# A change to a kernel

A Trainium2 kernel in Tile for eight cores. Each change is traced through the code before it is run; then its result is given, and at the end why.

## The inputs

From the reference program:

~~~python
kernel_name = 'mk_decoder_preln_d1_seqx_r4_7b2e3e'
~~~

The reference program's inputs, by name, type and shape, before any split over the cores:

~~~text
x: bfloat16 [4, 512, 512]
ctx_512: bfloat16 [4, 1601, 128]
L0_attn_wq: bfloat16 [512, 512]
L0_attn_bq: bfloat16 [512]
L0_attn_wk: bfloat16 [512, 512]
L0_attn_bk: bfloat16 [512]
L0_attn_wv: bfloat16 [512, 512]
L0_attn_bv: bfloat16 [512]
L0_attn_wo: bfloat16 [512, 512]
L0_attn_bo: bfloat16 [512]
L0_xattn_Wq: bfloat16 [512, 512]
L0_xattn_Wkv_expand: bfloat16 [1024, 128]
L0_xattn_Wout: bfloat16 [512, 512]
L0_ffn_proj1: bfloat16 [2048, 512]
L0_ffn_proj1_bias: bfloat16 [2048]
L0_ffn_proj2: bfloat16 [512, 2048]
L0_ffn_proj2_bias: bfloat16 [512]
L0_ffn_gate_w: bfloat16 [512, 8]
~~~

## The kernel

This version passes the check below.

~~~python
from contextlib import ExitStack
import concourse.bass as bass
from concourse import mybir
from concourse.libnrt import PhysicalAddress
from concourse.replica_groups import get_dma_mask_from_physical, logical_to_physical_core_id
BF = mybir.dt.bfloat16
F32 = mybir.dt.float32
I32 = mybir.dt.int32
AF = mybir.ActivationFunctionType
ALU = mybir.AluOpType
AX = mybir.AxisListType
ET = mybir.EngineType
P = 128
H = 16
SCALE = 1.0 / (32.0 ** 0.5)
EPS = 1e-5
RZ_LO, RZ_HI = 1e-28, 1e28
NEG = -3e38
F, L = 1, 0
CHIP = [list(range(8))]
def input_shard_spec():
    return {
        "x": (("core_a", "core_b"), None, None),
        "ctx_512": (("core_a", "core_b"), None, None),
    }
def kernel(tc, ins, outs):
    nc = tc.nc
    out = outs[0]
    x, ctx = ins["x"], ins["ctx_512"]
    with ExitStack() as es:
        wp = es.enter_context(tc.tile_pool(name="w", bufs=1))
        sb = es.enter_context(tc.tile_pool(name="sb", bufs=2))
        attn_scope = es.enter_context(ExitStack())
        ap = attn_scope.enter_context(tc.tile_pool(name="ap", bufs=1))
        early_scope = es.enter_context(ExitStack())
        wa = early_scope.enter_context(tc.tile_pool(name="wa", bufs=1))
        ps_s = es.enter_context(tc.tile_pool(name="ps_s", bufs=3, space=bass.MemoryType.PSUM))
        ps_p = es.enter_context(tc.tile_pool(name="ps_p", bufs=2, space=bass.MemoryType.PSUM))
        def pp(shape=(P, 512), dt=F32):
            return ps_p.tile(list(shape), dt, name="pp")
        def ss(shape=(P, 2, 512), dt=F32):
            return ps_s.tile(list(shape), dt, name="ss")
        xv = x[0].rearrange("(t i p) d -> i t p d", p=2, t=2)
        xin = [wa.tile([P, 2, 512], BF, name=f"xin{t}") for t in range(2)]
        for t in (F, L):
            nc.sync.dma_start(out=xin[t][:, 0, :], in_=xv[:, t, 0])
            nc.scalar.dma_start(out=xin[t][:, 1, :], in_=xv[:, t, 1])
        def wT(pool, name, src, rows, cols):
            t = pool.tile([P, cols // P, rows], BF, name=name)
            nc.sync.dma_start_transpose(out=t[:], in_=src)
            return t
        def colbias16(name, src, n):
            b16 = wp.tile([P, n // P], BF, name=name)
            with nc.allow_non_contiguous_dma(reason="small bias"):
                nc.sync.dma_start(out=b16[:], in_=src.rearrange("(m p) -> p m", p=P))
            return b16
        def rowbias(name, src, n=512):
            b16 = wp.tile([P, n], BF, name=name)
            nc.sync.dma_start(out=b16[:], in_=src.unsqueeze(0).to_broadcast([P, n]))
            return b16
        ctxT = wT(wp, "ctxT", ctx[0, 0:512, :], 512, 128)
        wkvT = wT(wp, "wkvT", ins["L0_xattn_Wkv_expand"][:, :], 1024, 128)
        pid_s = nc.sync.partition_id()
        lo_s = nc.sync.snap((pid_s % 2) * 256)
        hi_s = nc.sync.snap(((pid_s + 1) % 2) * 256)
        mine_s, theirs_s = bass.ds(lo_s, 256), bass.ds(hi_s, 256)
        wkT = wT(wa, "wkT", ins["L0_attn_wk"][mine_s, :], 256, 512)
        wqT = wT(wa, "wqT", ins["L0_attn_wq"][mine_s, :], 256, 512)
        bq = colbias16("bq", ins["L0_attn_bq"][mine_s], 256)
        wvT = wT(wa, "wvT", ins["L0_attn_wv"][mine_s, :], 256, 512)
        bv = rowbias("bv", ins["L0_attn_bv"][mine_s], 256)
        bo = rowbias("bo", ins["L0_attn_bo"][:])
        woT = wp.tile([P, 4, 512], BF, name="woT")
        for i, half in enumerate((mine_s, theirs_s)):
            nc.sync.dma_start_transpose(out=woT[:, 2 * i:2 * i + 2, :], in_=ins["L0_attn_wo"][:, half])
        w2qT = wT(wp, "w2qT", ins["L0_xattn_Wq"][:, :], 512, 512)
        p1b16 = colbias16("p1b16", ins["L0_ffn_proj1_bias"][:], 2048)
        p2b = rowbias("p2b", ins["L0_ffn_proj2_bias"][:])
        def late_loads():
            return (wT(wp, "w2oT", ins["L0_xattn_Wout"][:, :], 512, 512),
                    wT(wp, "p1T", ins["L0_ffn_proj1"][:, :], 2048, 512),
                    wT(wp, "p2T", ins["L0_ffn_proj2"][:, :], 512, 2048))
        pid_v = nc.vector.partition_id()
        par_v, par_v1 = nc.vector.snap(pid_v % 2), nc.vector.snap((pid_v + 1) % 2)
        par_g = nc.gpsimd.snap(nc.gpsimd.partition_id() % 2)
        onesf = wp.tile([P, P], F32, name="onesf")
        nc.vector.memset(onesf[:], 1.0)
        mhalf = wp.tile([P, 1], F32, name="mhalf")
        nc.vector.memset(mhalf[:], -0.5)
        warm = wp.tile([P, 1], F32, name="warm")
        nc.scalar.activation(warm[:], onesf[:, 0:1], AF.Exp)
        ident = wp.tile([P, P], BF, name="ident")
        nc.gpsimd.affine_select(out=ident[:], in_=onesf[:], pattern=[[-1, P]], base=0, channel_multiplier=1,
                                compare_op=ALU.is_equal, fill=0.0)
        vaug = wp.tile([P, 4, H // 2, 33], BF, name="vaug")
        v2aug = wp.tile([P, 4, H, 33], BF, name="v2aug")
        nc.vector.memset(vaug[:, :, :, 32:33], 1.0)
        nc.vector.memset(v2aug[:, :, :, 32:33], 1.0)
        onesb = wp.tile([P, 1], BF, name="onesb")
        nc.vector.memset(onesb[:], 1.0)
        zero = wp.tile([P, 512], BF, name="zero")
        nc.gpsimd.memset(zero[:], 0.0)
        junk = pp()
        masks = wp.tile([P, 2, 64], BF, name="masks")
        rzs = wp.tile([P, 64], F32, name="rzs")
        for p_ in range(2):
            nc.gpsimd.affine_select(out=masks[:, p_, :], in_=onesf[:, 0:64], pattern=[[2, 64]], base=p_,
                                    channel_multiplier=-1, compare_op=ALU.is_ge, fill=0.0)
        m2 = wp.tile([P, 2, 64], BF, name="m2")
        for a in range(2):
            nc.gpsimd.tensor_copy(m2[:, a, :], masks[:, bass.ds(par_g, 1), :].rearrange("p o f -> p (o f)"))
        def ln_stats(src, tag, bufs=2):
            st = sb.tile([P, 6], F32, name="st" + tag, bufs=bufs)
            nc.vector.bn_stats(out=st[:], in_=src)
            mv = sb.tile([P, 2], F32, name="mv" + tag, bufs=bufs)
            nc.vector.bn_aggr(out=mv[:], in_=st[:])
            ve = sb.tile([P, 1], F32, name="ve" + tag, bufs=bufs)
            nc.vector.tensor_scalar(ve[:], mv[:, 1:2], EPS, None, op0=ALU.add)
            rs = sb.tile([P, 1], F32, name="rs" + tag, bufs=bufs)
            nc.gpsimd.tensor_tensor(rs[:], ve[:], mhalf[:], op=ALU.pow)
            return mv, rs
        def keep_warm(ps, n):
            for _ in range(n):
                nc.tensor.matmul(ps, zero[:, 0:P], zero[:], start=True, stop=True, skip_group_check=True)
        def ln_first(srcs_):
            mk = lambda shape, dt, nm: [sb.tile(shape, dt, name=nm, bufs=4) for _ in range(4)]
            st, mv = mk([P, 6], F32, "sta"), mk([P, 2], F32, "mva")
            ve, rs, nb = mk([P, 1], F32, "vea"), mk([P, 1], F32, "rsa"), mk([P, 1], F32, "nba")
            h = mk([P, 512], BF, "ha")
            def aggr(ii):
                for i in ii:
                    nc.vector.bn_aggr(out=mv[i][:], in_=st[i][:])
                for i in ii:
                    nc.vector.tensor_scalar(ve[i][:], mv[i][:, 1:2], EPS, None, op0=ALU.add)
                    nc.gpsimd.tensor_tensor(rs[i][:], ve[i][:], mhalf[:], op=ALU.pow)
            def scale_act(i):
                nc.vector.tensor_scalar(nb[i][:], mv[i][:, 0:1], rs[i][:], -1.0, op0=ALU.mult, op1=ALU.mult)
                nc.scalar.activation(h[i][:], srcs_[i], AF.Identity, bias=nb[i][:], scale=rs[i][:])
            nc.vector.bn_stats(out=st[0][:], in_=srcs_[0])
            nc.vector.bn_stats(out=st[1][:], in_=srcs_[1])
            aggr((0, 1))
            nc.vector.bn_stats(out=st[2][:], in_=srcs_[2])
            scale_act(0)
            nc.vector.bn_stats(out=st[3][:], in_=srcs_[3])
            scale_act(1)
            aggr((2, 3))
            for i in (2, 3):
                nc.vector.tensor_scalar(h[i][:], srcs_[i], mv[i][:, 0:1], rs[i][:], op0=ALU.subtract, op1=ALU.mult)
            return h, rs
        def ln_apply(src, stats, tag, bufs=2):
            mv, rs = stats
            h = sb.tile([P, 512], BF, name="h" + tag, bufs=bufs)
            nc.vector.tensor_scalar(h[:], src, mv[:, 0:1], rs[:], op0=ALU.subtract, op1=ALU.mult)
            return h
        def h_transpose(h, dstT, evac):
            pt = pp((P, 4, P), BF)
            for k in range(4):
                nc.tensor.transpose(pt[:, k, :], h[:, k * P:(k + 1) * P], ident[:])
            if evac is None:
                return lambda: nc.vector.tensor_copy(dstT, pt[:])
            if evac == "act":
                nc.scalar.copy(dstT, pt[:])
            else:
                nc.vector.tensor_copy(dstT, pt[:])
        def ln(src, tag):
            return ln_apply(src, ln_stats(src, tag), tag)
        hAB = [wp.tile([P, 2, 4, P], BF, name=f"hAB{t}") for t in range(2)]
        kT = wp.tile([P, 2, 512], BF, name="kT")
        k2T = wp.tile([P, 4, 512], BF, name="k2T")
        qT = [wp.tile([P, 2, 2, P], BF, name=f"qT{t}") for t in range(2)]
        ob = [wp.tile([P, 256], BF, name=f"ob{t}") for t in range(2)]
        sendx = [wp.tile([P, 264], BF, name=f"sendx{t}") for t in range(2)]
        recvx = [wp.tile([P, 264], BF, name=f"recvx{t}") for t in range(2)]
        rzp = wp.tile([P, 2, 8], F32, name="rzp")
        q2T = [wp.tile([P, 4, P], BF, name=f"q2T{t}") for t in range(2)]
        xown = [wp.tile([P, 512], BF, name=f"xown{t}") for t in range(2)]
        x2 = [wp.tile([P, 512], F32, name=f"x2_{t}") for t in range(2)]
        x2hl = [wp.tile([P, 2, 512], BF, name=f"x2hl{t}") for t in range(2)]
        x3b = [wp.tile([P, 512], F32, name=f"x3b{t}") for t in range(2)]
        gT = [wp.tile([P, 16, P], BF, name=f"gT{t}") for t in range(2)]
        p1b = wp.tile([P, 16], F32, name="p1b")
        pieces = [(F, 0, 512), (L, 0, 256), (L, 256, 256)]
        mine = [wp.tile([P, n], BF, name=f"mine{i}") for i, (t, c0, n) in enumerate(pieces)]
        every = [wp.tile([P, 8, n], BF, name=f"every{i}") for i, (t, c0, n) in enumerate(pieces)]
        def hj(j):
            return hAB[j // 2][:, j % 2]
        def bcol(b):
            return b[:].unsqueeze(2).to_broadcast([P, 4, P])
        def proj_T(w, rhs, dst, bias, evac="dve", big=False, warm=0):
            ps = ss((P, 4, P)) if big else pp((P, 4, P))
            keep_warm(ps[:].rearrange("p a b -> p (a b)"), warm)
            for m in range(4):
                for k in range(4):
                    nc.tensor.matmul(ps[:, m, :], w[:, k, m * P:(m + 1) * P], rhs[:, k, :], start=k == 0, stop=k == 3)
            if bias is not None:
                nc.vector.tensor_tensor(dst, ps[:], bcol(bias), op=ALU.add)
            elif evac == "act":
                nc.scalar.copy(dst, ps[:])
            else:
                nc.vector.tensor_copy(dst, ps[:])
        def proj_k_half(ps, g, t):
            for k in range(4):
                nc.tensor.matmul(ps[:, 2 * t:2 * t + 2, :], wkT[:, k, g * P:(g + 1) * P], hAB[t][:, :, k, :],
                                 start=k == 0, stop=k == 3, skip_group_check=True)
        def proj_k_out(ps, g):
            src = ps[:].rearrange("p j q -> p (j q)")
            if g == 0:
                nc.scalar.copy(kT[:, g, :], src)
            else:
                nc.vector.tensor_copy(kT[:, g, :], src)
        def proj_q(t, g):
            ps = pp((P, 2 * P))
            for k in range(4):
                nc.tensor.matmul(ps[:], wqT[:, k, g * P:(g + 1) * P], hAB[t][:, :, k, :], start=k == 0, stop=k == 3)
            def evac():
                for p_, slot in enumerate((par_v, par_v1)):
                    dst = qT[t][:, g, bass.ds(slot, 1), :].rearrange("p o q -> p (o q)")
                    nc.vector.tensor_scalar(dst, ps[:, p_ * P:(p_ + 1) * P], bqf[:, g:g + 1], None, op0=ALU.add)
            return evac
        def proj_v(j):
            ps = pp((P, 256))
            for k in range(4):
                nc.tensor.matmul(ps[:], hj(j)[:, k, :], wvT[:, k, :], start=k == 0, stop=k == 3)
            return lambda: nc.vector.tensor_tensor(vaug[:, j, :, 0:32], ps[:].rearrange("p (h d) -> p h d", d=32),
                                                   bv[:].rearrange("p (h d) -> p h d", d=32), op=ALU.add)
        def k2(m):
            ps = pp()
            nc.tensor.matmul(ps[:], wkvT[:, 0, m * P:(m + 1) * P], ctxT[:, 0, :], start=True, stop=True)
            return lambda: nc.vector.tensor_copy(k2T[:, m, :], ps[:])
        def k2_pair(a):
            ps = ss()
            for i in range(2):
                m = 2 * a + i
                nc.tensor.matmul(ps[:, i, :], wkvT[:, 0, m * P:(m + 1) * P], ctxT[:, 0, :], start=True, stop=True)
            return lambda: nc.scalar.copy(k2T[:, 2 * a:2 * a + 2, :], ps[:])
        def v2_pair(a):
            ps = ss()
            for i in range(2):
                t = 2 * a + i
                nc.tensor.matmul(ps[:, i, :], ctxT[:, 0, t * P:(t + 1) * P], wkvT[:, 0, 512:1024], start=True, stop=True)
            return lambda: nc.scalar.copy(v2aug[:, 2 * a:2 * a + 2, :, 0:32], ps[:].rearrange("p t (h d) -> p t h d", d=32))
        def v2(t, copy=nc.vector.tensor_copy):
            ps = pp()
            nc.tensor.matmul(ps[:], ctxT[:, 0, t * P:(t + 1) * P], wkvT[:, 0, 512:1024], start=True, stop=True)
            return lambda: copy(v2aug[:, t, :, 0:32], ps[:].rearrange("p (h d) -> p h d", d=32))
        SELF = [(j, 0, j * P, P) for j in range(4)]
        CROSS = [[(1, 64, 0, 64), (0, 0, 64, P)],
                 [(3, 64, 0, 64), (2, 0, 64, P), (0, 0, 192, P), (1, 0, 320, P)]]
        PVORD = [[1, 0], [3, 2, 0, 1]]
        def scores(g, qT_, kT_, blocks, dst, off):
            tiles = [ss(), ss()]
            width = blocks[-1][2] + blocks[-1][3]
            for (j, q0, c0, w) in blocks:
                for h in range(4):
                    nc.tensor.matmul(tiles[h // 2][:, h % 2, c0:c0 + w], kT_[32 * h:32 * h + 32, g, j * P:(j + 1) * P],
                                     qT_[32 * h:32 * h + 32, g, q0:q0 + w], start=True, stop=True, skip_group_check=True)
            for a in range(2):
                nc.scalar.activation(dst[:, 2 * a:2 * a + 2, off:off + width], tiles[a][:, :, 0:width], AF.Exp, scale=SCALE)
        def s_self(t, sl, g):
            pT = ap.tile([P, 4, 512], BF, name="pT", bufs=8)
            scores(g, qT[t][:, :, sl, :], kT, SELF, pT, 0)
            return pT
        def s_cross(t, g):
            dst = pT2[t][g]
            scores(g, q2T[t], k2T, CROSS[t], dst, 64)
            return dst
        def mask(t, *gs):
            for g in gs:
                dst = pT2[t][g]
                mb = m2[:].rearrange("p a f -> p (a f)").unsqueeze(1).to_broadcast([P, 4, P])
                nc.vector.tensor_tensor(dst[:, :, 64:192], dst[:, :, 64:192], mb, op=ALU.mult)
        def pv_mm(gs, pts, v_, order, warm=0):
            bank = pp()
            keep_warm(bank[:], warm)
            ps = bank[:, 0:132 * len(gs)].rearrange("p (h d) -> p h d", d=33)
            n = len(order)
            for gi, g in enumerate(gs):
                for h in range(4):
                    for i, j in enumerate(order):
                        nc.tensor.matmul(ps[:, 4 * gi + h, :], pts[gi][:, h, i * P:(i + 1) * P],
                                         v_[:, j, 4 * g + h, :], start=i == 0, stop=i == n - 1)
            return ps
        def pv_out(ps, rz, dst):
            nc.vector.reciprocal(rz, ps[:, :, 32])
            nc.vector.tensor_tensor(dst.rearrange("p (h d) -> p h d", d=32), ps[:, :, 0:32],
                                    rz.unsqueeze(2).to_broadcast([P, ps.shape[1], 32]), op=ALU.mult)
        def o_transpose(chunks):
            pt = pp((P, 4, P), BF)
            for k in range(4):
                nc.tensor.transpose(pt[:, k, :], chunks[k], ident[:])
            oT = sb.tile([P, 4, P], BF, name="oT")
            return oT, lambda: nc.vector.tensor_copy(oT[:], pt[:])
        def chunks_of(*tiles):
            return [tl[:, k * P:(k + 1) * P] for tl in tiles for k in range(4 // len(tiles))]
        def o_proj(oT, w, res, dst, warm=0):
            ps = pp()
            keep_warm(ps[:], warm)
            for k in range(4):
                nc.tensor.matmul(ps[:], oT[:, k, :], w[:, k, :], start=k == 0, stop=k == 3)
            nc.vector.tensor_tensor(dst[:], ps[:], res[:], op=ALU.add)
        def x2_split(t):
            nc.gpsimd.tensor_copy(x2hl[t][:, 0, :], x2[t][:])
            nc.gpsimd.tensor_tensor(x2hl[t][:, 1, :], x2[t][:], x2hl[t][:, 0, :], op=ALU.subtract)
        def o2_res(t, warm=0):
            ps = pp()
            keep_warm(ps[:], warm)
            for i in range(2):
                nc.tensor.matmul(ps[:], ident[:], x2hl[t][:, i, :], start=i == 0, stop=False)
            return ps
        def x3_out(t, ps):
            nc.vector.tensor_copy(x3[t][:], ps[:])
        def res_mm(t, big):
            ps = ss((P, 512)) if big else pp()
            nc.tensor.matmul(ps[:], ident[:], xown[t][:], start=True, stop=False)
            nc.tensor.matmul(ps[:], ident[:], bo[:], start=False, stop=False)
            return ps
        def o_mm(ps, oT, w, between=None):
            for k in range(4):
                if k == 2 and between is not None:
                    between()
                nc.tensor.matmul(ps[:], oT[:, k, :], w[:, k, :], start=False, stop=k == 3)
        def ffn_up(t, h3T_, q0, q1, ps0=None):
            for quad in range(q0, q1):
                ps = ps0 if ps0 is not None else ss((P, 4, P))
                for mm in range(4):
                    m = 4 * quad + mm
                    for k in range(4):
                        nc.tensor.matmul(ps[:, mm, :], p1T[:, k, m * P:(m + 1) * P], h3T_[:, k, :], start=k == 0, stop=k == 3)
                for mm in range(4):
                    m = 4 * quad + mm
                    nc.scalar.activation(gT[t][:, m, :], ps[:, mm, :], AF.Gelu, bias=p1b[:, m:m + 1])
        def ffn_down(t, c0, n, between=None):
            ps = ss((P, n))
            for k in range(16):
                if k == 12 and between is not None:
                    between()
                nc.tensor.matmul(ps[:], gT[t][:, k, :], p2T[:, k, c0:c0 + n], start=k == 0, stop=k == 15)
            return ps
        bqf = wp.tile([P, 2], F32, name="bqf")
        S4 = [0, 1, 2, 3]
        with tc.manual_schedule(engines={ET.PE, ET.DVE, ET.Activation, ET.Pool}):
            for i in range(12):
                nc.tensor.matmul(junk[:], zero[:, 0:P], zero[:], start=True, stop=True)
            TOK = [2 * F, 2 * F + 1, 2 * L, 2 * L + 1]
            srcs = [xin[j // 2][:, j % 2, :] for j in TOK]
            hs, rs = ln_first(srcs)
            for r in recvx:
                nc.gpsimd.tensor_copy(r[:, 0:1], rs[3][:])
            k2_out = []
            for i, (j, evac) in enumerate(zip(TOK, ("act", "act", "act", "dve"))):
                h_transpose(hs[i], hj(j), evac)
                if i < 2:
                    k2_out.append(k2_pair(i))
            nc.vector.tensor_copy(bqf[:], bq[:])
            for e in k2_out:
                e()
        ob2 = [sb.tile([P, 512], BF, name="ob2") for _ in range(2)]
        h2T = [sb.tile([P, 4, P], BF, name="h2T") for _ in range(2)]
        h3T = [sb.tile([P, 4, P], BF, name="h3T") for _ in range(2)]
        x3 = [sb.tile([P, 512], F32, name="x3") for _ in range(2)]
        pTs, c = {}, {}
        def S(t, sl, g):
            pTs[t, sl, g] = s_self(t, sl, g)
        def S2(t, g):
            c[t, g] = s_cross(t, g)
        def pv1(t, sl):
            ps = pv_mm((0, 1), [pTs[t, sl, g] for g in (0, 1)], vaug, S4)
            def evac():
                if sl:
                    pv_out(ps, rzp[:, t, :], sendx[t][:, 0:256])
                    nc.vector.tensor_copy(sendx[t][:, 256:264], rzp[:, t, :])
                else:
                    pv_out(ps, rzs[:, 8 * t:8 * t + 8], ob[t][:])
            return evac
        def pv2(t, *gs, warm=0):
            ps = pv_mm(gs, [c[t, g] for g in gs], v2aug, PVORD[t], warm)
            z, n = 16 + 16 * t + 4 * gs[0], 4 * len(gs)
            return lambda: pv_out(ps, rzs[:, z:z + n], ob2[t][:, 128 * gs[0]:128 * gs[0] + 32 * n])
        def q2_half(t, a):
            ps = pp((P, 2, P))
            for i in range(2):
                m = 2 * a + i
                for k in range(4):
                    nc.tensor.matmul(ps[:, i, :], w2qT[:, k, m * P:(m + 1) * P], h2T[t][:, k, :], start=k == 0, stop=k == 3)
            return lambda: nc.vector.tensor_copy(q2T[t][:, 2 * a:2 * a + 2, :], ps[:])
        def x2_out(t, r):
            nc.vector.tensor_copy(x2[t][:], r[:])
        MANUAL = {ET.PE, ET.DVE, ET.Activation, ET.Pool}
        def to_partner(cc, t):
            for arm in tc.SwitchCoreId([ET.Pool], n=512):
                node = arm.node_id_4
                rank = arm.logical % 8
                peer = logical_to_physical_core_id(arm.logical - rank + (rank ^ 1), node)
                me = int(arm) % 128
                pa = PhysicalAddress.from_phys(peer, node_id=node)
                cc.remote_dma(recvx[t][:], sendx[t][:], remote_sem=cc.sems[t], pid=pa.pnc, routing_id=pa.rid,
                              dma_engine_mask=get_dma_mask_from_physical(me, peer))
                cc.wait_inc(cc.sems[t], bin(get_dma_mask_from_physical(peer, me)).count("1"), acquire=[recvx[t][:]])
        with tc.collective(replica_groups=CHIP, alternate_barrier_sems=True, shared_outs=[r[:] for r in recvx], sems=2) as cc:
            with tc.manual_schedule(engines=MANUAL):
                psk = [ss((P, 4, P)) for _ in range(2)]
                proj_k_half(psk[0], 0, F)
                proj_k_half(psk[0], 0, L)
                proj_k_out(psk[0], 0)
                e = proj_q(F, 0)
                e()
                proj_k_half(psk[1], 1, F)
                proj_k_half(psk[1], 1, L)
                S(F, 1, 0)
                f = proj_q(F, 1)
                proj_k_out(psk[1], 1)
                f()
                e = proj_v(0)
                e()
                S(F, 1, 1)
                e = proj_v(1)
                e()
                e = proj_v(2)
                e()
                e = proj_v(3)
                e()
                S(F, 0, 0)
                e = proj_q(L, 0)
                e()
                e = proj_q(L, 1)
                e()
                S(F, 0, 1)
                e = pv1(F, 1)
                e()
            to_partner(cc, F)
            with tc.manual_schedule(engines=MANUAL):
                nc.gpsimd.tensor_copy(p1b[:], p1b16[:])
                for t in (F, L):
                    nc.gpsimd.tensor_copy(xown[t][:], xin[t][:, bass.ds(par_g, 1), :].rearrange("p o d -> p (o d)"))
                early_scope.close()
                cross_scope = es.enter_context(ExitStack())
                ac = cross_scope.enter_context(tc.tile_pool(name="ac", bufs=1))
                pT2 = [[ac.tile([P, 4, 256 * (t + 1)], BF, name=f"pT2_{t}_{g}") for g in range(4)] for t in range(2)]
                for t in (F, L):
                    for g in range(4):
                        nc.gpsimd.memset(pT2[t][g][:, :, 0:64], 0.0)
                S(L, 1, 0)
                e = v2(0)
                f = pv1(F, 0)
                e()
                f()
                S(L, 1, 1)
                oT, e = o_transpose(chunks_of(ob[F], recvx[F]))
                rF = res_mm(F, False)
                e()
                o_mm(rF, oT, woT, between=lambda: S(L, 0, 0))
                st = ln_stats(rF[:], "b")
                x2_out(F, rF)
                f = pv1(L, 1)
                S(L, 0, 1)
                hF = ln_apply(x2[F][:], st, "b")
                f()
                v2b = v2_pair(1)
            to_partner(cc, L)
        w2oT, p1T, p2T = late_loads()
        with tc.manual_schedule(engines=MANUAL):
            f = h_transpose(hF, h2T[F][:], None)
            f()
            x2_split(F)
            e = q2_half(F, 0)
            v2b()
            f = pv1(L, 0)
            e()
            f()
            S2(F, 0)
            e = q2_half(F, 1)
            oT, f = o_transpose(chunks_of(ob[L], recvx[L]))
            e()
            f()
            rL = res_mm(L, False)
            S2(F, 1)
            o_mm(rL, oT, woT)
            S2(F, 2)
            mask(F, 0)
            st = ln_stats(rL[:], "b")
            x2_out(L, rL)
            hL = ln_apply(x2[L][:], st, "b")
            x2_split(L)
            e = v2(1)
            S2(F, 3)
            e()
            f = h_transpose(hL, h2T[L][:], None)
            f()
            g = pv2(F, 0)
            mask(F, 1)
            e = q2_half(L, 0)
            g()
            e()
            g = pv2(F, 1)
            S2(L, 0)
            g()
            mask(F, 2)
            f = q2_half(L, 1)
            f()
            mask(F, 3)
            g = pv2(F, 2)
            S2(L, 1)
            g()
            g = pv2(F, 3)
            g()
            S2(L, 2)
            mask(L, 0)
            ps = o2_res(F)
            oT, e = o_transpose(chunks_of(ob2[F]))
            e()
            S2(L, 3)
            for k in range(4):
                nc.tensor.matmul(ps[:], oT[:, k, :], w2oT[:, k, :], start=False, stop=k == 3)
            mask(L, 1)
            mask(L, 2)
            mask(L, 3)
            st = ln_stats(ps[:], "c")
            x3_out(F, ps)
            h = ln_apply(x3[F][:], st, "c")
            nc.gpsimd.tensor_tensor(x3b[F][:], x3[F][:], p2b[:], op=ALU.add)
            up0 = ss((P, 4, P))
            keep_warm(up0[:].rearrange("p a b -> p (a b)"), 3)
            e = pv2(L, 0, 1)
            f = h_transpose(h, h3T[F][:], None)
            f()
            e()
            nc.scalar.preload_act_table(AF.Gelu)
            keep_warm(up0[:].rearrange("p a b -> p (a b)"), 1)
            ffn_up(F, h3T[F], 0, 1, up0)
            e = pv2(L, 2, 3)
            e()
            ffn_up(F, h3T[F], 1, 2)
            oT, e = o_transpose(chunks_of(ob2[L]))
            e()
            ffn_up(F, h3T[F], 2, 3)
            ps = o2_res(L)
            for k in range(4):
                nc.tensor.matmul(ps[:], oT[:, k, :], w2oT[:, k, :], start=False, stop=k == 3)
            st = ln_stats(ps[:], "c")
            x3_out(L, ps)
            ffn_up(F, h3T[F], 3, 4)
            h = ln_apply(x3[L][:], st, "c")
            nc.gpsimd.tensor_tensor(x3b[L][:], x3[L][:], p2b[:], op=ALU.add)
            nc.gpsimd.tensor_copy(every[0][:, 0, 0:1], x3b[L][:, 0:1])
            psA = ffn_down(F, 0, 512, between=lambda: h_transpose(h, h3T[L][:], "dve"))
            nc.vector.tensor_tensor(mine[0][:], psA[:], x3b[F][:], op=ALU.add)
            ffn_up(L, h3T[L], 0, 2)
            for t in range(2):
                nc.vector.tensor_copy(rzs[:, 48 + 8 * t:56 + 8 * t], recvx[t][:, 256:264])
            okt = wp.tile([P, 64], F32, name="okt")
            nc.vector.tensor_scalar(okt[:], rzs[:], RZ_LO, None, op0=ALU.is_gt)
            nc.vector.scalar_tensor_tensor(okt[:], rzs[:], RZ_HI, okt[:], op0=ALU.is_lt, op1=ALU.mult)
            okm = wp.tile([P, 1], BF, name="okm")
            nc.vector.tensor_reduce(okm[:], okt[:], axis=AX.X, op=ALU.min)
            fl = pp((P, 1))
            flag = wp.tile([1, 1], I32, name="flag")
            nc.tensor.matmul(fl[0:1, :], okm[:], onesb[:], start=True, stop=True)
            nc.vector.tensor_scalar(flag[:], fl[0:1, :], 127.5, None, op0=ALU.is_lt)
            ffn_up(L, h3T[L], 2, 4)
            psBC = [ffn_down(L, 0, 256), ffn_down(L, 256, 256)]
        cross_scope.close()
        attn_scope.close()
        bad = nc.values_load(flag[0:1, 0:1], min_val=0, max_val=1)
        scope = dict(locals())
        with tc.If(bad > 0, preferred_fallthrough_block=False):
            with tc.tile_pool(name="fb", bufs=1) as fb:
                exact_attention(nc, fb, scope)
        ov = out[:, :, :].rearrange("b (t i p) d -> t i b p d", p=2, t=2)
        with tc.collective(replica_groups=CHIP, alternate_barrier_sems=True, shared_outs=[e[:] for e in every], sems=len(pieces)) as cc:
            for i in (1, 2):
                c0 = pieces[i][1]
                nc.vector.tensor_tensor(mine[i][:], psBC[i - 1][:], x3b[L][:, c0:c0 + 256], op=ALU.add)
            for arm in tc.SwitchCoreId([ET.Pool, ET.SP], n=512):
                node = arm.node_id_4
                rank = arm.logical % 8
                base = arm.logical - rank
                root = logical_to_physical_core_id(base, node)
                if rank:
                    pa = PhysicalAddress.from_phys(root, node_id=node)
                    mask = get_dma_mask_from_physical(int(arm) % 128, root)
                    for i in range(len(pieces)):
                        cc.remote_dma(every[i][:, rank, :], mine[i][:], remote_sem=cc.sems[i], pid=pa.pnc,
                                      routing_id=pa.rid, dma_engine_mask=mask)
                else:
                    total = sum(
                        bin(get_dma_mask_from_physical(logical_to_physical_core_id(base + r, node), root)).count("1")
                        for r in range(1, 8))
                    cc.wait_entry_barrier(synchronizes=[e[:] for e in every])
                    for i, (t, c0, n) in enumerate(pieces):
                        nc.gpsimd.tensor_copy(every[i][:, 0, :], mine[i][:])
                        cc.wait_inc(cc.sems[i], total, acquire=[every[i][:]])
                        ev = every[i][:].rearrange("i (b p) d -> i b p d", p=2)
                        if n == 512:
                            nc.sync.dma_start(out=ov[t], in_=ev)
                        else:
                            for p_ in range(2):
                                nc.sync.dma_start(out=ov[t, :, :, p_, c0:c0 + n], in_=ev[:, :, p_, :])
def exact_attention(nc, fb, v):
    pp, ss = v["pp"], v["ss"]
    ident, par_v = v["ident"], v["par_v"]
    def o_T(ob):
        obf = ob[:].rearrange("p g h d -> p (g h d)")
        oT, e = v["o_transpose"](v["chunks_of"](obf))
        e()
        return oT
    def attention(t, qT_, kT_, v_, tmap, negm, ob):
        for hd in range(H):
            g, r = hd // 4, 32 * (hd % 4)
            s = ss((P, 512))
            nc.tensor.matmul(s[:], qT_[r:r + 32, g, :], kT_[r:r + 32, g, :], start=True, stop=True)
            src = s[:]
            if negm is not None:
                sm = fb.tile([P, 512], F32, name="fsm")
                nc.vector.tensor_tensor(sm[:], src, negm, op=ALU.add)
                src = sm[:]
            mx = fb.tile([P, 1], F32, name="fmx")
            nc.vector.tensor_reduce(mx[:], src, axis=AX.X, op=ALU.max)
            nm = fb.tile([P, 1], F32, name="fnm")
            nc.vector.tensor_scalar(nm[:], mx[:], -SCALE, None, op0=ALU.mult)
            pn = fb.tile([P, 512], BF, name="fpn")
            nc.scalar.activation(pn[:], src, AF.Exp, scale=SCALE, bias=nm[:])
            pt = ss((P, 4, P), BF)
            for k in range(4):
                nc.tensor.transpose(pt[:, k, :], pn[:, k * P:(k + 1) * P], ident[:])
            pT = fb.tile([P, 4, P], BF, name="fpT")
            nc.vector.tensor_copy(pT[:], pt[:])
            o = pp((P, 33))
            for j in range(4):
                nc.tensor.matmul(o[:], pT[:, j, :], v_[:, tmap[j], hd, :], start=j == 0, stop=j == 3)
            rz = fb.tile([P, 1], F32, name="frz")
            nc.vector.reciprocal(rz[:], o[:, 32:33])
            nc.vector.tensor_scalar(ob[:, g, hd % 4, :], o[:, 0:32], rz[:], None, op0=ALU.mult)
    ins, hAB = v["ins"], v["hAB"]
    def full_T(name):
        nat = fb.tile([P, 4, 512], BF, name="fnat")
        nc.sync.dma_start(out=nat[:], in_=ins[name][:, :].rearrange("(m p) d -> p m d", p=P))
        w = fb.tile([P, 4, 512], BF, name="f" + name)
        for k in range(4):
            pt = pp((P, 4, P), BF)
            for m in range(4):
                nc.tensor.transpose(pt[:, m, :], nat[:, m, k * P:(k + 1) * P], ident[:])
            nc.vector.tensor_copy(w[:, k, :], pt[:].rearrange("p m q -> p (m q)"))
        return w
    def column(name):
        b16 = fb.tile([P, 4], BF, name="f" + name)
        with nc.allow_non_contiguous_dma(reason="small bias"):
            nc.sync.dma_start(out=b16[:], in_=ins[name][:].rearrange("(m p) -> p m", p=P))
        return b16[:].unsqueeze(2)
    wq, wk, wv, wo = (full_T(f"L0_attn_w{c}") for c in "qkvo")
    bq, bk = column("L0_attn_bq"), column("L0_attn_bk")
    bv = fb.tile([P, 512], BF, name="fbv")
    nc.sync.dma_start(out=bv[:], in_=ins["L0_attn_bv"][:].unsqueeze(0).to_broadcast([P, 512]))
    kTb = fb.tile([P, 4, 512], BF, name="kTb")
    vaug = fb.tile([P, 4, H, 33], BF, name="fvaug")
    nc.vector.memset(vaug[:, :, :, 32:33], 1.0)
    for m in range(4):
        ps = pp()
        for t in range(2):
            for k in range(4):
                nc.tensor.matmul(ps[:, 256 * t:256 * t + 256], wk[:, k, m * P:(m + 1) * P], hAB[t][:, :, k, :],
                                 start=k == 0, stop=k == 3, skip_group_check=True)
        nc.vector.tensor_tensor(kTb[:, m, :], ps[:], bk[:, m, :].to_broadcast([P, 512]), op=ALU.add)
        ps = pp()
        for k in range(4):
            nc.tensor.matmul(ps[:], hAB[m // 2][:, m % 2, k, :], wv[:, k, :], start=k == 0, stop=k == 3)
        nc.vector.tensor_tensor(vaug[:, m, :, 0:32], ps[:].rearrange("p (h d) -> p h d", d=32),
                                bv[:].rearrange("p (h d) -> p h d", d=32), op=ALU.add)
    for t in (F, L):
        hown = fb.tile([P, 4, P], BF, name="fhown")
        nc.vector.tensor_copy(hown[:], hAB[t][:, bass.ds(par_v, 1)].rearrange("p o k q -> p (o k) q"))
        qTf = fb.tile([P, 4, P], BF, name="fqT")
        ps = pp((P, 4, P))
        for m in range(4):
            for k in range(4):
                nc.tensor.matmul(ps[:, m, :], wq[:, k, m * P:(m + 1) * P], hown[:, k, :], start=k == 0, stop=k == 3)
        nc.vector.tensor_tensor(qTf[:], ps[:], bq.to_broadcast([P, 4, P]), op=ALU.add)
        negs = fb.tile([P, 2, 512], BF, name="fnegs")
        for p_ in range(2):
            nc.gpsimd.affine_select(out=negs[:, p_, :], in_=v["zero"][:], pattern=[[-1, 512]], base=256 * t + p_,
                                    channel_multiplier=2, compare_op=ALU.is_ge, fill=NEG)
        negm = fb.tile([P, 512], BF, name="fnegm")
        nc.vector.tensor_copy(negm[:], negs[:, bass.ds(par_v, 1), :].rearrange("p o f -> p (o f)"))
        ob = fb.tile([P, 4, 4, 32], BF, name="fob")
        attention(t, qTf, kTb, vaug, [0, 1, 2, 3], None, ob)
        r = v["res_mm"](t, False)
        v["o_mm"](r, o_T(ob), wo)
        h = v["ln"](r[:], "b")
        v["x2_out"](t, r)
        h2T = fb.tile([P, 4, P], BF, name="fh2T")
        v["h_transpose"](h, h2T[:], "dve")
        v["proj_T"](v["w2qT"], h2T, v["q2T"][t][:], None)
        ob = fb.tile([P, 4, 4, 32], BF, name="fob")
        attention(t, v["q2T"][t], v["k2T"], v["v2aug"], [0, 1, 2, 3], negm[:], ob)
        x3 = fb.tile([P, 512], F32, name="x3")
        v["o_proj"](o_T(ob), v["w2oT"], v["x2"][t], x3)
        h3T = fb.tile([P, 4, P], BF, name="fh3T")
        v["h_transpose"](v["ln"](x3[:], "c"), h3T[:], "dve")
        nc.gpsimd.tensor_tensor(v["x3b"][t][:], x3[:], v["p2b"][:], op=ALU.add)
        v["ffn_up"](t, h3T, 0, 4)
        ps = v["ffn_down"](t, 0, 512)
        if t == F:
            nc.vector.tensor_tensor(v["mine"][0][:], ps[:], v["x3b"][t][:], op=ALU.add)
        else:
            for i in range(2):
                nc.vector.tensor_copy(v["psBC"][i][:], ps[:, 256 * i:256 * i + 256])
~~~

## The check

Each version is built for the chip and then run in the instruction-level simulator with its race detector on. The run must end, and the outputs must be finite and agree with the reference within bounds. A version can fail by a data race, a semaphore race, a deadlock, NaN or inf, wrong values, a read of memory that it has not written, or a refusal by the build. The simulator fills memory that was never written with NaN and refuses most reads of bytes that still belong to an earlier tile. Tile gives a tile its slot at its first write; tiles of one tag take their slots in the order in which the code first writes them, while other ready work may be reordered; a deadlock over slots is found when the kernel is built. The race detector takes semaphore waits and drains, with what follows from them, as order. Queue order serves between TensorE's matmuls and transposes, except in the row-tile case below; on another engine it does not order a compute instruction's write after an earlier compute instruction's read, whatever the distance. It also counts as data races, when nothing orders them, two engines on one PSUM bank and 32-partition quadrant, reads included; two matmuls from different row tiles of one tiling mode into one bank and quadrant; and two Pool instructions in which different Q7 cores both read or both write the same 16 partitions, the cores being counted from each operand's start partition. A wait on an engine's compute instruction covers its earlier compute instructions. Most reads of SBUF or PSUM bytes last written under another tensor's name are refused, padding included.

## Change 1, to the kernel above

~~~diff
--- before.py
+++ after.py
@@ -34,12 +34,16 @@
         ap = attn_scope.enter_context(tc.tile_pool(name="ap", bufs=1))
         early_scope = es.enter_context(ExitStack())
         wa = early_scope.enter_context(tc.tile_pool(name="wa", bufs=1))
-        ps_s = es.enter_context(tc.tile_pool(name="ps_s", bufs=3, space=bass.MemoryType.PSUM))
-        ps_p = es.enter_context(tc.tile_pool(name="ps_p", bufs=2, space=bass.MemoryType.PSUM))
-        def pp(shape=(P, 512), dt=F32):
-            return ps_p.tile(list(shape), dt, name="pp")
-        def ss(shape=(P, 2, 512), dt=F32):
-            return ps_s.tile(list(shape), dt, name="ss")
+        psum = es.enter_context(tc.tile_pool(name="ps", bufs=1, space=bass.MemoryType.PSUM))
+        turn = {"pp": 0, "ss": 0}
+        def slot(kind, n, shape, dt, s):
+            s = turn[kind] if s is None else s
+            turn[kind] = (s + 1) % n
+            return psum.tile(list(shape), dt, name=f"{kind}{s}")
+        def pp(shape=(P, 512), dt=F32, s=None):
+            return slot("pp", 2, shape, dt, s)
+        def ss(shape=(P, 2, 512), dt=F32, s=None):
+            return slot("ss", 3, shape, dt, s)
         xv = x[0].rearrange("(t i p) d -> i t p d", p=2, t=2)
         xin = [wa.tile([P, 2, 512], BF, name=f"xin{t}") for t in range(2)]
         for t in (F, L):
@@ -152,8 +156,8 @@
             h = sb.tile([P, 512], BF, name="h" + tag, bufs=bufs)
             nc.vector.tensor_scalar(h[:], src, mv[:, 0:1], rs[:], op0=ALU.subtract, op1=ALU.mult)
             return h
-        def h_transpose(h, dstT, evac):
-            pt = pp((P, 4, P), BF)
+        def h_transpose(h, dstT, evac, pt=None):
+            pt = pp((P, 4, P), BF) if pt is None else pt
             for k in range(4):
                 nc.tensor.transpose(pt[:, k, :], h[:, k * P:(k + 1) * P], ident[:])
             if evac is None:
@@ -233,6 +237,10 @@
                 m = 2 * a + i
                 nc.tensor.matmul(ps[:, i, :], wkvT[:, 0, m * P:(m + 1) * P], ctxT[:, 0, :], start=True, stop=True)
             return lambda: nc.scalar.copy(k2T[:, 2 * a:2 * a + 2, :], ps[:])
+        def v2_last(t):
+            ps = ss((P, 512))
+            nc.tensor.matmul(ps[:], ctxT[:, 0, t * P:(t + 1) * P], wkvT[:, 0, 512:1024], start=True, stop=True)
+            return lambda: nc.scalar.copy(v2aug[:, t, :, 0:32], ps[:].rearrange("p (h d) -> p h d", d=32))
         def v2_pair(a):
             ps = ss()
             for i in range(2):
@@ -247,8 +255,8 @@
         CROSS = [[(1, 64, 0, 64), (0, 0, 64, P)],
                  [(3, 64, 0, 64), (2, 0, 64, P), (0, 0, 192, P), (1, 0, 320, P)]]
         PVORD = [[1, 0], [3, 2, 0, 1]]
-        def scores(g, qT_, kT_, blocks, dst, off):
-            tiles = [ss(), ss()]
+        def scores(g, qT_, kT_, blocks, dst, off, slots=(None, None)):
+            tiles = [ss(s=i) for i in slots]
             width = blocks[-1][2] + blocks[-1][3]
             for (j, q0, c0, w) in blocks:
                 for h in range(4):
@@ -260,38 +268,43 @@
             pT = ap.tile([P, 4, 512], BF, name="pT", bufs=8)
             scores(g, qT[t][:, :, sl, :], kT, SELF, pT, 0)
             return pT
-        def s_cross(t, g):
+        def s_cross(t, g, slots):
             dst = pT2[t][g]
-            scores(g, q2T[t], k2T, CROSS[t], dst, 64)
+            scores(g, q2T[t], k2T, CROSS[t], dst, 64, slots)
             return dst
         def mask(t, *gs):
             for g in gs:
                 dst = pT2[t][g]
                 mb = m2[:].rearrange("p a f -> p (a f)").unsqueeze(1).to_broadcast([P, 4, P])
                 nc.vector.tensor_tensor(dst[:, :, 64:192], dst[:, :, 64:192], mb, op=ALU.mult)
-        def pv_mm(gs, pts, v_, order, warm=0):
-            bank = pp()
-            keep_warm(bank[:], warm)
-            ps = bank[:, 0:132 * len(gs)].rearrange("p (h d) -> p h d", d=33)
+        def pv_bank(n, ps=None):
+            ps = pp() if ps is None else ps
+            return ps[:, 0:132 * n].rearrange("p (h d) -> p h d", d=33)
+        def pv_mm(ps, gi, g, pt, v_, order):
             n = len(order)
-            for gi, g in enumerate(gs):
-                for h in range(4):
-                    for i, j in enumerate(order):
-                        nc.tensor.matmul(ps[:, 4 * gi + h, :], pts[gi][:, h, i * P:(i + 1) * P],
-                                         v_[:, j, 4 * g + h, :], start=i == 0, stop=i == n - 1)
-            return ps
+            for h in range(4):
+                for i, j in enumerate(order):
+                    nc.tensor.matmul(ps[:, 4 * gi + h, :], pt[:, h, i * P:(i + 1) * P], v_[:, j, 4 * g + h, :],
+                                     start=i == 0, stop=i == n - 1)
         def pv_out(ps, rz, dst):
             nc.vector.reciprocal(rz, ps[:, :, 32])
             nc.vector.tensor_tensor(dst.rearrange("p (h d) -> p h d", d=32), ps[:, :, 0:32],
                                     rz.unsqueeze(2).to_broadcast([P, ps.shape[1], 32]), op=ALU.mult)
-        def o_transpose(chunks):
-            pt = pp((P, 4, P), BF)
+        def o_transpose(chunks, s=None):
+            pt = pp((P, 4, P), BF, s=s)
             for k in range(4):
                 nc.tensor.transpose(pt[:, k, :], chunks[k], ident[:])
             oT = sb.tile([P, 4, P], BF, name="oT")
             return oT, lambda: nc.vector.tensor_copy(oT[:], pt[:])
         def chunks_of(*tiles):
             return [tl[:, k * P:(k + 1) * P] for tl in tiles for k in range(4 // len(tiles))]
+        def o_chunks(ob, k0, n):
+            pt = pp((P, n, P), BF)
+            for k in range(n):
+                nc.tensor.transpose(pt[:, k, :], ob[:, (k0 + k) * P:(k0 + k + 1) * P], ident[:])
+            oT = sb.tile([P, n, P], BF, name=f"oT_{n}_{k0}", bufs=1)
+            nc.scalar.copy(oT[:], pt[:])
+            return [oT[:, k, :] for k in range(n)]
         def o_proj(oT, w, res, dst, warm=0):
             ps = pp()
             keep_warm(ps[:], warm)
@@ -301,16 +314,15 @@
         def x2_split(t):
             nc.gpsimd.tensor_copy(x2hl[t][:, 0, :], x2[t][:])
             nc.gpsimd.tensor_tensor(x2hl[t][:, 1, :], x2[t][:], x2hl[t][:, 0, :], op=ALU.subtract)
-        def o2_res(t, warm=0):
-            ps = pp()
-            keep_warm(ps[:], warm)
+        def o2_res(t, ps=None):
+            ps = pp() if ps is None else ps
             for i in range(2):
                 nc.tensor.matmul(ps[:], ident[:], x2hl[t][:, i, :], start=i == 0, stop=False)
             return ps
         def x3_out(t, ps):
             nc.vector.tensor_copy(x3[t][:], ps[:])
-        def res_mm(t, big):
-            ps = ss((P, 512)) if big else pp()
+        def res_mm(t, big, s=None):
+            ps = ss((P, 512)) if big else pp(s=s)
             nc.tensor.matmul(ps[:], ident[:], xown[t][:], start=True, stop=False)
             nc.tensor.matmul(ps[:], ident[:], bo[:], start=False, stop=False)
             return ps
@@ -361,27 +373,43 @@
         pTs, c = {}, {}
         def S(t, sl, g):
             pTs[t, sl, g] = s_self(t, sl, g)
-        def S2(t, g):
-            c[t, g] = s_cross(t, g)
+        def S2(t, g, slots=(None, None)):
+            c[t, g] = s_cross(t, g, slots)
+        def pv1_part(ps, t, sl, g):
+            pv_mm(ps, g, g, pTs[t, sl, g], vaug, S4)
+        def pv1_out(ps, t, sl):
+            if sl:
+                pv_out(ps, rzp[:, t, :], sendx[t][:, 0:256])
+                nc.vector.tensor_copy(sendx[t][:, 256:264], rzp[:, t, :])
+            else:
+                pv_out(ps, rzs[:, 8 * t:8 * t + 8], ob[t][:])
         def pv1(t, sl):
-            ps = pv_mm((0, 1), [pTs[t, sl, g] for g in (0, 1)], vaug, S4)
-            def evac():
-                if sl:
-                    pv_out(ps, rzp[:, t, :], sendx[t][:, 0:256])
-                    nc.vector.tensor_copy(sendx[t][:, 256:264], rzp[:, t, :])
-                else:
-                    pv_out(ps, rzs[:, 8 * t:8 * t + 8], ob[t][:])
-            return evac
-        def pv2(t, *gs, warm=0):
-            ps = pv_mm(gs, [c[t, g] for g in gs], v2aug, PVORD[t], warm)
-            z, n = 16 + 16 * t + 4 * gs[0], 4 * len(gs)
-            return lambda: pv_out(ps, rzs[:, z:z + n], ob2[t][:, 128 * gs[0]:128 * gs[0] + 32 * n])
-        def q2_half(t, a):
+            ps = pv_bank(2)
+            for g in (0, 1):
+                pv1_part(ps, t, sl, g)
+            return lambda: pv1_out(ps, t, sl)
+        def pv2_part(ps, gi, t, g):
+            pv_mm(ps, gi, g, c[t, g], v2aug, PVORD[t])
+        def pv2_out(ps, t, g0, n):
+            z = 16 + 16 * t + 4 * g0
+            pv_out(ps, rzs[:, z:z + 4 * n], ob2[t][:, 128 * g0:128 * (g0 + n)])
+        def pv2(t, *gs, ps=None):
+            ps = pv_bank(len(gs), ps)
+            for gi, g in enumerate(gs):
+                pv2_part(ps, gi, t, g)
+            return lambda: pv2_out(ps, t, gs[0], len(gs))
+        def q2_col(t, ps, i, m):
+            for k in range(4):
+                nc.tensor.matmul(ps[:, i, :], w2qT[:, k, m * P:(m + 1) * P], h2T[t][:, k, :], start=k == 0, stop=k == 3)
+        def q2_pair(t):
             ps = pp((P, 2, P))
+            for m in range(2):
+                q2_col(t, ps, m, m)
+                nc.vector.tensor_copy(q2T[t][:, m, :], ps[:, m, :])
+        def q2_half(t, a, s=None):
+            ps = pp((P, 2, P), s=s)
             for i in range(2):
-                m = 2 * a + i
-                for k in range(4):
-                    nc.tensor.matmul(ps[:, i, :], w2qT[:, k, m * P:(m + 1) * P], h2T[t][:, k, :], start=k == 0, stop=k == 3)
+                q2_col(t, ps, i, 2 * a + i)
             return lambda: nc.vector.tensor_copy(q2T[t][:, 2 * a:2 * a + 2, :], ps[:])
         def x2_out(t, r):
             nc.vector.tensor_copy(x2[t][:], r[:])
@@ -462,74 +490,80 @@
             f = h_transpose(hF, h2T[F][:], None)
             f()
             x2_split(F)
-            e = q2_half(F, 0)
+            own = pv_bank(2)
+            pv1_part(own, L, 0, 0)
+            v2c = v2_last(1)
             v2b()
-            f = pv1(L, 0)
+            v2c()
+            q2_pair(F)
+            pv1_part(own, L, 0, 1)
+            S2(F, 0)
+            pv1_out(own, L, 0)
+            pq, po = turn["pp"] ^ 1, turn["pp"]
+            e = q2_half(F, 1, pq)
+            oT, f = o_transpose(chunks_of(ob[L], recvx[L]), po)
+            f()
             e()
+            S2(F, 1)
+            mask(F, 0)
+            rL = res_mm(L, False, po)
+            sl = turn["ss"]
+            sa, sb_, sc = (sl + 1) % 3, (sl + 2) % 3, sl
+            o_mm(rL, oT, woT, between=lambda: S2(F, 2))
+            mask(F, 1)
+            st = ln_stats(rL[:], "b")
+            o01 = pv_bank(2)
+            pv2_part(o01, 0, F, 0)
+            S2(F, 3)
+            pv2_part(o01, 1, F, 1)
+            mask(F, 2)
+            oF = o2_res(F, ss((P, 512), s=sa))
+            pv2_out(o01, F, 0, 2)
+            g2 = pv2(F, 2, ps=ss((P, 512), s=sb_))
+            oT01 = o_chunks(ob2[F], 0, 2)
+            nc.scalar.copy(x2[L][:], rL[:])
+            hL = ln_apply(rL[:], st, "b")
+            f = h_transpose(hL, h2T[L][:], None, ss((P, 4, P), BF, s=sc))
+            x2_split(L)
+            mask(F, 3)
+            g2()
             f()
-            S2(F, 0)
-            e = q2_half(F, 1)
-            oT, f = o_transpose(chunks_of(ob[L], recvx[L]))
+            g3 = pv2(F, 3, ps=pp(s=pq))
+            g3()
+            def o2_part(k, lhs):
+                nc.tensor.matmul(oF[:], lhs, w2oT[:, k, :], start=False, stop=k == 3)
+            o2_part(0, oT01[0])
+            oT2 = o_chunks(ob2[F], 2, 1)
+            q2_pair(L)
+            o2_part(1, oT01[1])
+            oT3 = o_chunks(ob2[F], 3, 1)
+            S2(L, 0, (sc, sb_))
+            o2_part(2, oT2[0])
+            o2_part(3, oT3[0])
+            e = q2_half(L, 1)
+            S2(L, 1, (sc, sb_))
+            st = ln_stats(oF[:], "c")
+            x3_out(F, oF)
             e()
+            h = ln_apply(x3[F][:], st, "c")
+            nc.gpsimd.tensor_tensor(x3b[F][:], x3[F][:], p2b[:], op=ALU.add)
+            S2(L, 2, (sa, sc))
+            wl = pp()
+            keep_warm(wl[:], 3)
+            f = h_transpose(h, h3T[F][:], None)
+            S2(L, 3, (sb_, sa))
+            mask(L, 0)
             f()
-            rL = res_mm(L, False)
-            S2(F, 1)
-            o_mm(rL, oT, woT)
-            S2(F, 2)
-            mask(F, 0)
-            st = ln_stats(rL[:], "b")
-            x2_out(L, rL)
-            hL = ln_apply(x2[L][:], st, "b")
-            x2_split(L)
-            e = v2(1)
-            S2(F, 3)
-            e()
-            f = h_transpose(hL, h2T[L][:], None)
-            f()
-            g = pv2(F, 0)
-            mask(F, 1)
-            e = q2_half(L, 0)
-            g()
-            e()
-            g = pv2(F, 1)
-            S2(L, 0)
-            g()
-            mask(F, 2)
-            f = q2_half(L, 1)
-            f()
-            mask(F, 3)
-            g = pv2(F, 2)
-            S2(L, 1)
-            g()
-            g = pv2(F, 3)
-            g()
-            S2(L, 2)
-            mask(L, 0)
-            ps = o2_res(F)
-            oT, e = o_transpose(chunks_of(ob2[F]))
-            e()
-            S2(L, 3)
-            for k in range(4):
-                nc.tensor.matmul(ps[:], oT[:, k, :], w2oT[:, k, :], start=False, stop=k == 3)
             mask(L, 1)
             mask(L, 2)
             mask(L, 3)
-            st = ln_stats(ps[:], "c")
-            x3_out(F, ps)
-            h = ln_apply(x3[F][:], st, "c")
-            nc.gpsimd.tensor_tensor(x3b[F][:], x3[F][:], p2b[:], op=ALU.add)
-            up0 = ss((P, 4, P))
-            keep_warm(up0[:].rearrange("p a b -> p (a b)"), 3)
-            e = pv2(L, 0, 1)
-            f = h_transpose(h, h3T[F][:], None)
-            f()
+            nc.scalar.preload_act_table(AF.Gelu)
+            ffn_up(F, h3T[F], 0, 1)
+            e = pv2(L, 0, 1, ps=wl)
             e()
-            nc.scalar.preload_act_table(AF.Gelu)
-            keep_warm(up0[:].rearrange("p a b -> p (a b)"), 1)
-            ffn_up(F, h3T[F], 0, 1, up0)
+            ffn_up(F, h3T[F], 1, 2)
             e = pv2(L, 2, 3)
             e()
-            ffn_up(F, h3T[F], 1, 2)
             oT, e = o_transpose(chunks_of(ob2[L]))
             e()
             ffn_up(F, h3T[F], 2, 3)
~~~

### Trace

1. Hunks in order.
   - Pools: `ps_s` (tag `ss`, bufs 3) and `ps_p` (tag `pp`, bufs 2) become one PSUM pool with bufs=1 and tags `pp0`, `pp1`, `ss0`..`ss2`. A Python counter `turn`, or an explicit `s`, picks the tag.
   - `h_transpose` accepts a given PSUM tile.
   - `v2_last`: one-bank tile in an `ss` tag, evacuated by ScalarE.
   - `scores`/`s_cross`: explicit slots.
   - `pv_mm` is split into `pv_bank`, `pv_mm`, `pv_out`; `o_transpose` takes `s`; `o_chunks` is new (a `pp` tile, then `nc.scalar.copy` into `oT_{n}_{k0}`).
   - `o2_res`, `res_mm`: optional tile or slot.
   - `pv1`/`pv2`/`q2` helpers are split; `q2_pair` copies column by column.
   - The last scheduled section is reordered around `pq`, `po`, `sa`, `sb_`, `sc`.

2. PSUM space. Tags `pp0` and `pp1` hold at most 2 KiB per partition each; `ss0`..`ss2` hold `[P, 2, 512]` F32, 4 KiB each. 2·2 + 3·4 = 16 KiB, exactly the eight banks that the Trainium skill's PSUM page gives. It fits.

3. What the pool hunk changes in meaning. Before, a new `ss` tile took any free slot of three. Now `return psum.tile(list(shape), dt, name=f"{kind}{s}")` binds it to one slot by name, with bufs=1. A new `ss1` tile must wait for the previous `ss1` tile's last accessor even if `ss0` and `ss2` are free. Each reuse therefore needs every access of the old tile to come first.

4. First two sections by hand. `junk` is pp0; the four `h_transpose` tiles are pp1, pp0, pp1, pp0; the `k2_pair` tiles are ss0 and ss1. Then `turn` is pp=1, ss=2. `psk` gets ss2 and ss0. `S(F,1,0)` takes ss1 and ss2; psk[0] in ss2 is read by `proj_k_out(psk[0], 0)` earlier. `S(F,1,1)` takes ss0 and ss1 after `proj_k_out(psk[1], 1)`. `S(F,0,0)`: ss2, ss0. `S(F,0,1)`: ss1, ss2, so ss=0. The `pp` chain ends with `pv1(F,1)` in pp1, so pp=0. These reuses follow their evacuations.

5. Third section. `S(L,1,0)`: ss0, ss1. `v2(0)`: pp0; `pv1(F,0)`: pp1. `S(L,1,1)`: ss2, ss0. `o_transpose`: pp0; `rF`: pp1. `S(L,0,0)`: ss1, ss2. `pv1(L,1)`: pp0. `S(L,0,1)`: ss0, ss1. `v2_pair(1)`: ss2. State: pp=1, ss=0. `rF` is last read by `x2_out(F, rF)`, before pp1 is reused. No cycle here.

6. Last section, start. `h_transpose(hF...)`: pp1. `own`: pp0, after `f()` has read `pv1(L,1)`. `v2_last(1)`: ss0. `v2b()` reads ss2 and `v2c()` reads ss0. `q2_pair(F)`: pp1.
   Does `q2_pair` race, with TensorE writing column 1 while VectorE copies column 0 of the same bank? Both accesses are on one tile, and Tile serialises same-bank pairs of two engines within a tensor. The second column's `start=True` clears only bits, and column 0 is complete by then. Closed.

7. `S2(F,0)`: ss1, ss2, so ss=0. `pv1_out(own, L, 0)` is the last read of pp0. `pq, po = turn["pp"] ^ 1, turn["pp"]` gives pq=1, po=0. `q2_half(F, 1, pq)`: pp1, turn 0. `o_transpose(..., po)`: pp0, turn 1. `f()` and `e()` evacuate both. `S2(F,1)`: ss0, ss1, turn 2. `rL = res_mm(L, False, po)`: pp0, turn 1. `sl` = 2, so sa=0, sb_=1, sc=2. `S2(F,2)`: ss2, ss0, turn 1.

8. `o01 = pv_bank(2)` calls `pp()` with turn 1: pp1, turn becomes 0. `S2(F,3)`: ss1, ss2. `oF` is ss0 and `g2` is ss1; both earlier tiles were read by their Exp. Masks (F,0), (F,1) and (F,2) come before the `pv2` parts that read them.

9. `oT01 = o_chunks(ob2[F], 0, 2)`: inside, `pt = pp((P, n, P), BF)` with turn 0, so pp0. Which tile holds pp0? It is `rL`. Has `rL` had its last access? `ln_stats(rL[:], "b")` precedes, but `nc.scalar.copy(x2[L][:], rL[:])` and `hL = ln_apply(rL[:], st, "b")` both follow `o_chunks`.
   The transposes must therefore wait until both of those reads release `rL`.

10. Could those reads run first? The section is under `tc.manual_schedule(engines=MANUAL)`, which names Activation, so ScalarE keeps the written order. In that order `nc.scalar.copy(oT[:], pt[:])` of `o_chunks` comes before `nc.scalar.copy(x2[L][:], rL[:])`. The cycle is: transposes into pp0 wait for `rL`'s release; the release waits for ScalarE's copy of `rL`; that copy stands behind ScalarE's copy of `pt`; that one waits for the transposes. The ScalarE queue is strict FIFO by the Trainium skill's PSUM page, so nothing at run time undoes it.

11. Does the cycle depend on the starting parity? With `own` in slot T, `q2_pair` takes the other and leaves turn = T, so po = T. `rL` in po leaves turn = 1−T; `o01` takes 1−T and leaves T. `o_chunks` lands on po either way. The finding holds for both parities.

12. The rest of the section. `h_transpose(hL...)` into ss2 follows the Exp of `S2(F,3)`. `g3` in pp1 follows `pv2_out(o01...)`. `oT2`: pp0; `q2_pair(L)`: pp1; `oT3`: pp0; `q2_half(L,1)`: pp1. `S2(L,0)` and `S2(L,1)`: ss2, ss1. `S2(L,2)` takes ss0 and ss2 after `x3_out(F, oF)`. `S2(L,3)`: ss1, ss0, so turn 1. `wl` is pp0 and `h_transpose` pp1. No second cycle appears here.

13. Tail and fallback. FFN tiles: quads of F in ss1, ss2, ss0, ss1; `psA` in ss2; quads of L in ss0, ss1, ss2, ss0. `psBC` gets ss1 and ss2, so turn is 0. `exact_attention` is built whatever `bad` is. Its `s = ss((P, 512))` is ss0, but `pt = ss((P, 4, P), BF)` is ss1, held by `psBC[0]`. That tile is still written by `nc.vector.tensor_copy(v["psBC"][i][:], ...)` and read in the final collective. Releasing it waits for instructions after the If, while the If waits for the release. Under the old pool the third slot was free and served every such tile; with the named tags it cannot. This is a second cycle, independent of step 10.

14. Operand legality of new lines. `nc.scalar.copy(x2[L][:], rL[:])` reads PSUM and writes F32 in SBUF, as ScalarE may. `x2_split` on Pool touches SBUF only. bf16 transposes write even, unit-step runs. No illegal operand is found.

15. Weighing. Two certain waits in a circle over slots: `rL` against `o_chunks` in pp0, and `psBC` against the fallback's `ss` rotation. Both are fixed by tag names and written order, so they are met at the build, before any race or value could show. The forecast is a deadlock over PSUM slots.

Verdict before the run: it deadlocks (chance of passing: 3 in 100).

### Result

The version deadlocked.

~~~text
concourse.bass_interp.DeadlockException: Deadlock detected!
Tile pp0_3004 (needed by I-3005, InstMatmult from kernel.py::304) is waiting for a slot of tag 'pp0' (without tag= or offset=, a tile's tag is its name) of pool 'ps' (bufs=1); all of that tag's slots are held by pp0_2892.
If the tiles on a line above must be live at the same time, raise bufs= for their tag or give some of them another tag.
Core 0, ins I-3006, InstMatmult from kernel.py::304 deadlocked waiting for instruction I-3005, InstMatmult from kernel.py::304 to start in instruction I-3006
Core 0, ins I-3008, InstTensorCopy from kernel.py::306 deadlocked waiting for instruction I-3006, InstMatmult from kernel.py::304 to complete in instruction I-3008
Core 0, ins I-3008, InstTensorCopy from kernel.py::306 deadlocked waiting for instruction I-3005, InstMatmult from kernel.py::304 to complete in instruction I-3008
Core 0, ins I-3009, InstTensorCopy from kernel.py::524 deadlocked waiting for instruction I-3008, InstTensorCopy from kernel.py::306 to start in instruction I-3009
Core 0, ins I-3011, InstTensorScalarPtr from kernel.py::157 deadlocked waiting for instruction I-3009, InstTensorCopy from kernel.py::524 to complete in instruction I-3011
Core 0, ins I-3013, InstMatmult from kernel.py::162 deadlocked waiting for instruction I-3011, InstTensorScalarPtr from kernel.py::157 to complete in instruction I-3013
Core 0, ins I-3013, InstMatmult from kernel.py::162 deadlocked waiting for instruction I-3006, InstMatmult from kernel.py::304 to start in instruction I-3013
Core 0, ins I-3014, InstMatmult from kernel.py::162 deadlocked waiting for instruction I-3011, InstTensorScalarPtr from kernel.py::157 to complete in instruction I-3014
Core 0, ins I-3014, InstMatmult from kernel.py::162 deadlocked waiting for instruction I-3013, InstMatmult from kernel.py::162 to start in instruction I-3014
Core 0, ins I-3015, InstMatmult from kernel.py::162 deadlocked waiting for
~~~

## Trying a fix

Steps 9 and 10 found it: `pp0_3004`, first written by I-3005, needs `rL`'s slot, held as `pp0_2892`; I-3008, then I-3009, close the circle. The message is cut. Both `rL` reads must precede `o_chunks`. Step 13's `psBC` fault needs the fallback confined to `ss0`.

~~~diff
--- before.py
+++ after.py
@@ -36,5 +36,5 @@
         wa = early_scope.enter_context(tc.tile_pool(name="wa", bufs=1))
         psum = es.enter_context(tc.tile_pool(name="ps", bufs=1, space=bass.MemoryType.PSUM))
-        turn = {"pp": 0, "ss": 0}
+        turn = {"pp": 0, "ss": 0, "ss_n": 3}
         def slot(kind, n, shape, dt, s):
             s = turn[kind] if s is None else s
@@ -44,5 +44,5 @@
             return slot("pp", 2, shape, dt, s)
         def ss(shape=(P, 2, 512), dt=F32, s=None):
-            return slot("ss", 3, shape, dt, s)
+            return slot("ss", turn["ss_n"], shape, dt, s)
         xv = x[0].rearrange("(t i p) d -> i t p d", p=2, t=2)
         xin = [wa.tile([P, 2, 512], BF, name=f"xin{t}") for t in range(2)]
@@ -521,7 +521,7 @@
             pv2_out(o01, F, 0, 2)
             g2 = pv2(F, 2, ps=ss((P, 512), s=sb_))
-            oT01 = o_chunks(ob2[F], 0, 2)
             nc.scalar.copy(x2[L][:], rL[:])
             hL = ln_apply(rL[:], st, "b")
+            oT01 = o_chunks(ob2[F], 0, 2)
             f = h_transpose(hL, h2T[L][:], None, ss((P, 4, P), BF, s=sc))
             x2_split(L)
@@ -599,4 +599,5 @@
         with tc.If(bad > 0, preferred_fallthrough_block=False):
             with tc.tile_pool(name="fb", bufs=1) as fb:
+                turn["ss"], turn["ss_n"] = 0, 1
                 exact_attention(nc, fb, scope)
         ov = out[:, :, :].rearrange("b (t i p) d -> t i b p d", p=2, t=2)
~~~

With both reads of `rL` written first, pp0 is free when the transposes need it, and the later tag sequence is unchanged. In the fallback every `ss` tile lands in `ss0`, whose previous reader comes first, while `psBC` keeps `ss1` and `ss2`. No PSUM is added. The remaining risk is a race or a slot fault hidden behind the first deadlock; recounting the section shows none, so a pass is likely. Chance of passing: 86 in 100.

The patched version passed the check.

The run confirms that the four hunks together pass; none was tested alone, and the patched version was not run on a chip. The patch cures the fault. "Both `rL` reads must precede `o_chunks`" is too strong: `pp1` would also serve, since `pv2_out(o01, F, 0, 2)` has read its holder. With `pp0` the transposes wait for those reads; with `pp1` they would not.

## Why change 1 failed

With one slot per tag, a new tile waits for every access of the old one, while ScalarE keeps its written order; this comes from the code and the message. Before the change no other `pp` tile was first written between `rL`'s first write and its last read, and the fallback had the third `ss` slot. With one slot per tag, tiles live past the If need slots that its tiles never ask for.

On a chip. The build stops while the instructions are being ordered, so no program exists and nothing reaches a chip.

The trace in hindsight. Step 9 decided it, and step 10 closed the circle. Step 1 is wrong in one detail that carries no weight: `pv_out` stands unchanged in the diff, and `pv_mm` is split only into `pv_bank` and a `pv_mm` for one group.

Step 10 took from `manual_schedule` that ScalarE keeps the written order; the message confirms it, with I-3009 waiting for I-3008.

Step 13 named a second circle. The printed part of the message shows only the first, and no version with the second alone was run. The recount agrees with the step: the turn is 0 after `psBC` takes `ss1` and `ss2`. The patched version does not have it: `turn["ss"], turn["ss_n"] = 0, 1` keeps every fallback `ss` tile in `ss0`.

To carry over. When a PSUM pool with several slots becomes named tags of one slot turned by a counter, follow the counter to each new tile. Check that no access of that tag's previous tile has to wait, through data or through an engine's kept order, for the new tile's first write.
